# Attention heads phase: moving the denominator add to GpSimd and the product-sum evacuation to ScalarE

A Trainium2 kernel in raw Bass, reviewed for correctness before it was run.

## The reference

~~~python
import numpy as np
import jax
import jax.numpy as jnp
def _softmax(x, axis=-1):
    return jax.nn.softmax(x, axis=axis)
def _gelu(x):
    return jax.nn.gelu(x, approximate=True)
def _silu(x):
    return jax.nn.silu(x)
def _sigmoid(x):
    return jax.nn.sigmoid(x)
def _layernorm(x, axis=-1, eps=1e-05):
    m = jnp.mean(x, axis=axis, keepdims=True)
    v = jnp.var(x, axis=axis, keepdims=True)
    return (x - m) / jnp.sqrt(v + eps)
def _scatter_add(tgt, idx, src, axis=0):
    return tgt.at[idx].add(src)
def _segment_sum(src, seg, n):
    return jax.ops.segment_sum(src, seg, n)
kernel_name = 'mk_gnn_ffn_d2_gnn_r16_7dde6c'
def setup_inputs(seed: int=0):
    np.random.seed(seed)
    _w = jnp.asarray
    def _rec_inputs():
        import jax
        import jax.numpy as jnp
        _gk = jax.random.key(seed)
        x = -0.0003713 + 1 * jax.random.normal(jax.random.fold_in(_gk, 1), (3125, 256), jnp.float32)
        _s = jax.random.randint(jax.random.fold_in(_gk, 2), (50000,), 0, 3125, jnp.int32)
        _d = jax.random.randint(jax.random.fold_in(_gk, 3), (50000,), 0, 3125, jnp.int32)
        _loop = jnp.arange(3125, dtype=jnp.int32)
        src = jnp.concatenate([_s, _d, _loop])
        dst = jnp.concatenate([_d, _s, _loop])
        _o = jnp.argsort(dst, stable=True)
        src = src[_o]
        dst = dst[_o]
        edge_attr_8 = 0.000735704 + 1.0001 * jax.random.normal(jax.random.fold_in(_gk, 12), (103125, 8), jnp.float32)
        return (x, src, dst, edge_attr_8)
    x, src, dst, edge_attr_8 = _rec_inputs()
    def _L0_gnn_setup():
        import jax, jax.numpy as jnp
        import numpy as np
        from jax.ops import segment_max, segment_sum
        N_NODES = 3125
        N_EDGES = 50000
        IN_CH = 256
        HEADS = 8
        OUT_CH = 32
        NEG_SLOPE = 0.2
        EPS = 1e-16
        key = jax.random.key(seed)
        k1, k2, k3, k4, k5 = jax.random.split(key, 5)
        x = jax.random.normal(k1, (N_NODES, IN_CH), dtype=jnp.float32)
        edge_index = jax.random.randint(k2, (2, N_EDGES), 0, N_NODES, dtype=jnp.int64)
        W = jax.random.normal(k3, (HEADS * OUT_CH, IN_CH), dtype=jnp.float32) * (1.0 / np.sqrt(IN_CH))
        a_left = jax.random.normal(k4, (HEADS, OUT_CH), dtype=jnp.float32) * (1.0 / np.sqrt(OUT_CH))
        a_right = jax.random.normal(k5, (HEADS, OUT_CH), dtype=jnp.float32) * (1.0 / np.sqrt(OUT_CH))
        return {'x': x, 'edge_index': edge_index, 'W': W, 'a_left': a_left, 'a_right': a_right}
    _L0_gnn_all = _L0_gnn_setup()
    _L0_gnn_in = {k: v for k, v in _L0_gnn_all.items() if k in ('W', 'a_left', 'a_right')}
    del _L0_gnn_all
    def _L0_ffn_setup():
        import jax, jax.numpy as jnp
        import numpy as np
        D_MODEL = 256
        N_EXPERTS = 16
        HIDDEN = 512
        SCALE = 0.02
        key = jax.random.key(seed)
        ks = jax.random.split(key, 5)
        x = jax.random.normal(ks[0], (4, 512, D_MODEL), dtype=jnp.float32)
        gate_w = jax.random.normal(ks[1], (D_MODEL, N_EXPERTS), dtype=jnp.float32) * SCALE
        gate_b = jnp.zeros((N_EXPERTS,), dtype=jnp.float32)
        w1 = jax.random.normal(ks[2], (N_EXPERTS, D_MODEL, HIDDEN), dtype=jnp.float32) * SCALE
        w2 = jax.random.normal(ks[3], (N_EXPERTS, D_MODEL, HIDDEN), dtype=jnp.float32) * SCALE
        w3 = jax.random.normal(ks[4], (N_EXPERTS, HIDDEN, D_MODEL), dtype=jnp.float32) * SCALE
        return {'x': x, 'gate_w': gate_w, 'gate_b': gate_b, 'w1': w1, 'w2': w2, 'w3': w3}
    _L0_ffn_all = _L0_ffn_setup()
    _L0_ffn_in = {k: v for k, v in _L0_ffn_all.items() if k in ('gate_w', 'gate_b', 'w1', 'w2', 'w3')}
    del _L0_ffn_all
    def _L1_gnn_setup():
        import jax, jax.numpy as jnp
        import numpy as np
        N = 1250
        E = 20000
        D_IN = 256
        D_H = 256
        D_E = 8
        NEG_SLOPE = 0.2
        def gat_conv(x, src, dst, W, a_src, a_dst, b):
            h = x @ W
            s = h @ a_src
            d = h @ a_dst
            alpha = jax.nn.leaky_relu(s[src] + d[dst], NEG_SLOPE)
            n = h.shape[0]
            m = jax.ops.segment_max(alpha, dst, num_segments=n)
            ex = jnp.exp(alpha - m[dst])
            denom = jax.ops.segment_sum(ex, dst, num_segments=n)
            w = ex / (denom[dst] + 1e-16)
            out = jax.ops.segment_sum(h[src] * w[:, None], dst, num_segments=n)
            return out + b
        key = jax.random.key(seed)
        ks = jax.random.split(key, 12)
        x = jax.random.normal(ks[0], (N, D_IN), jnp.float32)
        edge_index = jax.random.randint(ks[1], (2, E), 0, N, dtype=jnp.int32)
        edge_attr = jax.random.normal(ks[2], (E, D_E), jnp.float32)
        batch = jnp.zeros((N,), jnp.int32)
        def gat_params(k, d_in):
            k1, k2, k3 = jax.random.split(k, 3)
            W = jax.random.normal(k1, (d_in, D_H), jnp.float32) * (1.0 / np.sqrt(d_in))
            a_s = jax.random.normal(k2, (D_H,), jnp.float32) * 0.1
            a_d = jax.random.normal(k3, (D_H,), jnp.float32) * 0.1
            b = jnp.zeros((D_H,), jnp.float32)
            return (W, a_s, a_d, b)
        W1, as1, ad1, b1 = gat_params(ks[3], D_IN)
        W2, as2, ad2, b2 = gat_params(ks[4], D_H)
        W3, as3, ad3, b3 = gat_params(ks[5], D_H)
        return dict(x=x, edge_index=edge_index, edge_attr=edge_attr, batch=batch, W1=W1, as1=as1, ad1=ad1, b1=b1, W2=W2, as2=as2, ad2=ad2, b2=b2, W3=W3, as3=as3, ad3=ad3, b3=b3)
    _L1_gnn_all = _L1_gnn_setup()
    _L1_gnn_in = {k: v for k, v in _L1_gnn_all.items() if k in ('W1', 'as1', 'ad1', 'b1', 'W2', 'as2', 'ad2', 'b2', 'W3', 'as3', 'ad3', 'b3')}
    del _L1_gnn_all
    def _L1_ffn_setup():
        import jax, jax.numpy as jnp
        import numpy as np
        B, S, D = (8, 256, 256)
        H = 4 * D
        CAPACITY = 0.5
        key = jax.random.key(seed)
        ks = jax.random.split(key, 6)
        x = jax.random.normal(ks[0], (B, S, D), dtype=jnp.float32)
        attention_mask = jnp.zeros((B, 1, 1, S), dtype=jnp.float32)
        wr = jax.random.normal(ks[1], (D, 1), dtype=jnp.float32) * 0.02
        br = jnp.zeros((1,), dtype=jnp.float32)
        w1 = jax.random.normal(ks[2], (D, H), dtype=jnp.float32) * 0.02
        b1 = jnp.zeros((H,), dtype=jnp.float32)
        w2 = jax.random.normal(ks[3], (H, D), dtype=jnp.float32) * 0.02
        b2 = jnp.zeros((D,), dtype=jnp.float32)
        return {'x': x, 'attention_mask': attention_mask, 'wr': wr, 'br': br, 'w1': w1, 'b1': b1, 'w2': w2, 'b2': b2}
    _L1_ffn_all = _L1_ffn_setup()
    _L1_ffn_in = {k: v for k, v in _L1_ffn_all.items() if k in ('attention_mask', 'wr', 'br', 'w1', 'b1', 'w2', 'b2')}
    del _L1_ffn_all
    return {'x': x, 'src': src, 'dst': dst, 'edge_attr_8': edge_attr_8, 'L0_gnn_W': _L0_gnn_in['W'], 'L0_gnn_a_left': _L0_gnn_in['a_left'], 'L0_gnn_a_right': _L0_gnn_in['a_right'], 'L0_ffn_gate_w': _L0_ffn_in['gate_w'], 'L0_ffn_gate_b': _L0_ffn_in['gate_b'], 'L0_ffn_w1': _L0_ffn_in['w1'], 'L0_ffn_w2': _L0_ffn_in['w2'], 'L0_ffn_w3': _L0_ffn_in['w3'], 'L1_gnn_W1': _L1_gnn_in['W1'], 'L1_gnn_as1': _L1_gnn_in['as1'], 'L1_gnn_ad1': _L1_gnn_in['ad1'], 'L1_gnn_b1': _L1_gnn_in['b1'], 'L1_gnn_W2': _L1_gnn_in['W2'], 'L1_gnn_as2': _L1_gnn_in['as2'], 'L1_gnn_ad2': _L1_gnn_in['ad2'], 'L1_gnn_b2': _L1_gnn_in['b2'], 'L1_gnn_W3': _L1_gnn_in['W3'], 'L1_gnn_as3': _L1_gnn_in['as3'], 'L1_gnn_ad3': _L1_gnn_in['ad3'], 'L1_gnn_b3': _L1_gnn_in['b3'], 'L1_ffn_attention_mask': _L1_ffn_in['attention_mask'], 'L1_ffn_wr': _L1_ffn_in['wr'], 'L1_ffn_br': _L1_ffn_in['br'], 'L1_ffn_w1': _L1_ffn_in['w1'], 'L1_ffn_b1': _L1_ffn_in['b1'], 'L1_ffn_w2': _L1_ffn_in['w2'], 'L1_ffn_b2': _L1_ffn_in['b2']}
def reference(x, src, dst, edge_attr_8, L0_gnn_W, L0_gnn_a_left, L0_gnn_a_right, L0_ffn_gate_w, L0_ffn_gate_b, L0_ffn_w1, L0_ffn_w2, L0_ffn_w3, L1_gnn_W1, L1_gnn_as1, L1_gnn_ad1, L1_gnn_b1, L1_gnn_W2, L1_gnn_as2, L1_gnn_ad2, L1_gnn_b2, L1_gnn_W3, L1_gnn_as3, L1_gnn_ad3, L1_gnn_b3, L1_ffn_attention_mask, L1_ffn_wr, L1_ffn_br, L1_ffn_w1, L1_ffn_b1, L1_ffn_w2, L1_ffn_b2):
    import jax
    import jax.numpy as jnp
    def _L0_gnn_ref(x, edge_index, W, a_left, a_right):
        import jax, jax.numpy as jnp
        import numpy as np
        from jax.ops import segment_max, segment_sum
        N_NODES = 3125
        N_EDGES = 50000
        IN_CH = 256
        HEADS = 8
        OUT_CH = 32
        NEG_SLOPE = 0.2
        EPS = 1e-16
        N = x.shape[0]
        H, C = (HEADS, OUT_CH)
        loops = jnp.arange(N, dtype=edge_index.dtype)
        src = jnp.concatenate([edge_index[0], loops])
        dst = jnp.concatenate([edge_index[1], loops])
        Wh = (x @ W.T).reshape(N, H, C)
        e_left = jnp.einsum('nhc,hc->nh', Wh, a_left)
        e_right = jnp.einsum('nhc,hc->nh', Wh, a_right)
        e = e_left[src] + e_right[dst]
        e = jnp.where(e >= 0, e, NEG_SLOPE * e)
        e_max = segment_max(e, dst, num_segments=N)
        e_max = jnp.where(jnp.isfinite(e_max), e_max, 0.0)
        e_exp = jnp.exp(e - e_max[dst])
        denom = segment_sum(e_exp, dst, num_segments=N)
        alpha = e_exp / (denom[dst] + EPS)
        out = segment_sum(Wh[src] * alpha[:, :, None], dst, num_segments=N)
        return out.reshape(N, H * C)
    def _L0_ffn_ref(x, gate_w, gate_b, w1, w2, w3):
        import jax, jax.numpy as jnp
        import numpy as np
        D_MODEL = 256
        N_EXPERTS = 16
        HIDDEN = 512
        SCALE = 0.02
        n_experts = w1.shape[0]
        logits = jnp.einsum('bsd,de->bse', x, gate_w) + gate_b
        probs = jax.nn.softmax(logits, axis=-1)
        top_probs, top_idx = jax.lax.top_k(probs, 2)
        top_probs = top_probs / jnp.sum(top_probs, axis=-1, keepdims=True)
        dispatch = jnp.sum(jax.nn.one_hot(top_idx, n_experts, dtype=x.dtype) * top_probs[..., None], axis=-2)
        h1 = jnp.einsum('bsd,edh->bseh', x, w1)
        h2 = jnp.einsum('bsd,edh->bseh', x, w2)
        hidden = jax.nn.silu(h1) * h2
        expert_out = jnp.einsum('bseh,eho->bseo', hidden, w3)
        return jnp.einsum('bseo,bse->bso', expert_out, dispatch)
    def _L1_gnn_ref(x, edge_index, edge_attr, batch, W1, as1, ad1, b1, W2, as2, ad2, b2, W3, as3, ad3, b3):
        import jax, jax.numpy as jnp
        import numpy as np
        N = 1250
        E = 20000
        D_IN = 256
        D_H = 256
        D_E = 8
        NEG_SLOPE = 0.2
        def gat_conv(x, src, dst, W, a_src, a_dst, b):
            h = x @ W
            s = h @ a_src
            d = h @ a_dst
            alpha = jax.nn.leaky_relu(s[src] + d[dst], NEG_SLOPE)
            n = h.shape[0]
            m = jax.ops.segment_max(alpha, dst, num_segments=n)
            ex = jnp.exp(alpha - m[dst])
            denom = jax.ops.segment_sum(ex, dst, num_segments=n)
            w = ex / (denom[dst] + 1e-16)
            out = jax.ops.segment_sum(h[src] * w[:, None], dst, num_segments=n)
            return out + b
        norms = jnp.linalg.norm(x, axis=1, keepdims=True)
        norms = jnp.where(norms == 0, 1e-08, norms)
        x = x / norms
        loop = jnp.arange(N, dtype=edge_index.dtype)
        src = jnp.concatenate([edge_index[0], loop])
        dst = jnp.concatenate([edge_index[1], loop])
        x = jax.nn.gelu(gat_conv(x, src, dst, W1, as1, ad1, b1), approximate=False)
        x = jax.nn.gelu(gat_conv(x, src, dst, W2, as2, ad2, b2), approximate=False)
        x = jax.nn.gelu(gat_conv(x, src, dst, W3, as3, ad3, b3), approximate=False)
        return x
    def _L1_ffn_ref(x, attention_mask, wr, br, w1, b1, w2, b2):
        import jax, jax.numpy as jnp
        import numpy as np
        B, S, D = (8, 256, 256)
        H = 4 * D
        CAPACITY = 0.5
        b, s, d = x.shape
        weights = (jnp.einsum('bsd,do->bso', x, wr) + br)[..., 0]
        k = max(1, int(CAPACITY * s))
        kk = k - 1 if k > 1 else 1
        _, idx = jax.lax.top_k(weights, k)
        sel_idx = idx[:, :kk]
        sel = jnp.take_along_axis(x, sel_idx[:, :, None], axis=1)
        h = jax.nn.gelu(jnp.einsum('bkd,dh->bkh', sel, w1) + b1)
        y = jnp.einsum('bkh,hd->bkd', h, w2) + b2
        w_sel = jnp.take_along_axis(weights, sel_idx, axis=1)
        y = y * w_sel[..., None]
        batch_idx = jnp.arange(b)[:, None]
        processed = jnp.zeros_like(x).at[batch_idx, sel_idx].set(y)
        return processed + x
    edge_index = jnp.stack([src, dst])
    batch0 = jnp.zeros((3125,), jnp.int32)
    x = x + _L0_gnn_ref(_layernorm(x, axis=-1), edge_index, L0_gnn_W, L0_gnn_a_left, L0_gnn_a_right)
    x = x + _L0_ffn_ref(_layernorm(x, axis=-1)[None], L0_ffn_gate_w, L0_ffn_gate_b, L0_ffn_w1, L0_ffn_w2, L0_ffn_w3)[0]
    x = x + _L1_gnn_ref(_layernorm(x, axis=-1), edge_index, edge_attr_8, batch0, L1_gnn_W1, L1_gnn_as1, L1_gnn_ad1, L1_gnn_b1, L1_gnn_W2, L1_gnn_as2, L1_gnn_ad2, L1_gnn_b2, L1_gnn_W3, L1_gnn_as3, L1_gnn_ad3, L1_gnn_b3)
    x = x + _L1_ffn_ref(_layernorm(x, axis=-1)[None], L1_ffn_attention_mask, L1_ffn_wr, L1_ffn_br, L1_ffn_w1, L1_ffn_b1, L1_ffn_w2, L1_ffn_b2)[0]
    return x
_drawn_inputs = setup_inputs
def setup_inputs(seed=0):
    import zlib
    import numpy as np
    out = dict(_drawn_inputs(seed))
    spreads = {'L0_ffn_gate_b': (0.0, 0.754),
     'L1_gnn_b1': (0.0, 0.658),
     'L1_gnn_b2': (0.0, 0.302),
     'L1_gnn_b3': (0.0, 0.1),
     'L1_ffn_b1': (0.0, 0.8),
     'L1_ffn_b2': (0.0, 0.682)}
    factors = {'L0_ffn_gate_w': 3.738,
     'L0_ffn_w1': 3.483,
     'L0_ffn_w2': 3.447,
     'L0_ffn_w3': 3.437,
     'L1_gnn_W1': 8.0,
     'L1_gnn_as1': 8.0,
     'L1_gnn_ad1': 8.0,
     'L1_gnn_W2': 4.389,
     'L1_gnn_as2': 8.0,
     'L1_gnn_ad2': 8.0,
     'L1_gnn_as3': 8.0,
     'L1_gnn_ad3': 8.0,
     'L1_ffn_wr': 3.729,
     'L1_ffn_w1': 4.712,
     'L1_ffn_w2': 4.41}
    for name, (base, spread) in spreads.items():
        noise = np.random.default_rng([zlib.crc32(name.encode()), seed]).standard_normal(out[name].shape)
        drawn = base * np.exp(spread * noise) if base else spread * noise
        out[name] = jnp.asarray(drawn.astype(out[name].dtype))
    for name, factor in factors.items():
        out[name] = (out[name] * factor).astype(out[name].dtype)
    return out
~~~

## The kernel before

This version passed the check below.

Parts that the change does not touch are left out, as marked.

~~~python
import numpy as np
import concourse.bass as bass
from concourse import mybir
from contextlib import ExitStack
F32 = mybir.dt.float32
BF16 = mybir.dt.bfloat16
I32 = mybir.dt.int32
ALU = mybir.AluOpType
ACT = mybir.ActivationFunctionType
AX = mybir.AxisListType
P = 128
N = 3125
D = 256
E = 103125
HEADS, CH = 8, 32
NB = -(-N // P)
NP = NB * P
DL = 16
SA, SC = 8, 392
NS = SA * SC
assert NS >= N and DL * SA == P
WIN = NP // DL
WPB = P // DL
RUN = 40
assert WIN % RUN == 0
ET = -(-E // P)
EC = -(-ET // P)
GROUP = 6
ECOL = ET + GROUP
SLOPE = 0.2
PAD = 4000.0
BIG = 1024.0
NEG = -1.0e30
WQ, WPQ = 2, WIN // 2
HG = P // CH
PASSES = HEADS // HG
FULL = N // P
PART = 5
NPART = NB // PART
EXTRA = N - FULL * P
assert NPART * PART == NB and EXTRA > 0
def new_semaphore(nc, g, name):
    s = nc.alloc_semaphore(name)
# ... lines 44 to 62 left out
def edges_nodes_phase(nc, g, src, dst, x_in, w, a_l, a_r, hx, spare):
    with ExitStack() as ctx:
        sb = lambda n, s, d=F32: ctx.enter_context(nc.sbuf_tensor(n, s, d))
        sem = lambda n: new_semaphore(nc, g, n)
        NK = -(-ET // GROUP) - 1
# ... lines 68 to 81 left out
        psT = [ctx.enter_context(nc.psum_tensor(f"psT{i}", [P, 512], F32)) for i in range(2)]
# ... lines 83 to 88 left out
        R = D + 2 * HEADS
        NL = -(-HEADS * NB // P)
        LR = HEADS * NB // NL
# ... lines 92 to 103 left out
        A = sb("p0_A", [P, 2, 2 * HEADS])
# ... lines 105 to 107 left out
        psX = [ctx.enter_context(nc.psum_tensor(f"p0_x{i}", [P, 512], F32)) for i in range(2)]
        psH = [ctx.enter_context(nc.psum_tensor(f"p0_h{i}", [P, 512], F32)) for i in range(2)]
        psW = [ctx.enter_context(nc.psum_tensor(f"p0_w{i}", [P, 512], F32)) for i in range(2)]
# ... lines 111 to 117 left out
        def _(sp):
# ... lines 119 to 128 left out
            for i, v_ in enumerate((a_l, a_r)):
                fl = v_.rearrange("h c -> (h c)")
                for h in range(HEADS):
                    k, j = h // heads_per_half, h % heads_per_half
                    sp.dma_start(A[j * CH:(j + 1) * CH, k, i * HEADS + h:i * HEADS + h + 1],
                                 fl[h * CH:(h + 1) * CH].rearrange("(p o) -> p o", o=1)).then_inc(s_a, 16)
            sp.wait_ge(s_mm, 1)
            for k in range(2):
                for q in range(EC):
# ... lines 138 to 155 left out
        def _(pool):
            io = lambda o, pat, base, cm: nc.gpsimd.iota(o, pat, base=base, channel_multiplier=cm,
                                                         allow_small_or_imprecise_dtypes=True).then_inc(s_ci, 1)
            nc.gpsimd.memset(A[:, :, :], 0.0).then_inc(s_z, 1)
            nc.gpsimd.memset(g["ident"][:, :], 0.0).then_inc(s_ci, 1)
            pool.wait_ge(s_ci, 1)
            nc.gpsimd.affine_select(out=g["ident"][:, :], in_=g["ident"][:, :], compare_op=ALU.not_equal,
# ... lines 163 to 171 left out
            io(g["first"][:, :], [[-P, WIN]], 0, 0)
            nc.gpsimd.memset(srcT[:, ET:ECOL], PAD).then_inc(s_ci, 1)
            nc.gpsimd.memset(dstT[:, ET:ECOL], PAD).then_inc(s_ci, 1)
        @block.tensor
        def _(pe):
# ... lines 177 to 221 left out
        def _(act):
# ... lines 223 to 232 left out
            for k, o in enumerate((srcT, dstT)):
                for q in range(EC):
                    n = k * EC + q
                    r = min(P, ET - q * P)
                    act.wait_ge(s_T, n + 1)
                    nc.scalar.activation(o[:, q * P:q * P + r], psT[n % 2][:, 0:r], ACT.Copy).then_inc(s_Tc, 1)
            def root(p):
                part = slice(p * PART, (p + 1) * PART)
# ... lines 241 to 243 left out
            for k in range(2):
                act.wait_ge(s_wT, k + 1)
                nc.scalar.activation(wT[:, k, :], psW[k][:, 0:D], ACT.Copy).then_inc(s_wTc, 1)
            act.wait_ge(s_wTc, 2)
            for k in range(2):
                nc.scalar.activation(wx[:, k, 0:D], wT[:, k, :], ACT.Copy).then_inc(s_wx, 1)
            for k in range(2):
                act.wait_ge(s_wa, k + 1)
                nc.scalar.activation(wx[:, k, D + HEADS:R], psW[k][:, D:D + HEADS], ACT.Copy, scale=-1.0).then_inc(s_wx, 1)
                nc.scalar.activation(wx[:, k, D:D + HEADS], psW[k][:, D + HEADS:D + 2 * HEADS], ACT.Copy,
                                     scale=1.0 - SLOPE).then_inc(s_wx, 1)
            def copy_x(b):
# ... lines 256 to 258 left out
                nc.scalar.activation(xT[:, b % 2, :, :].rearrange("p k n -> p (k n)"), psX[b % 2][:, 0:2 * P],
                                     ACT.Copy).then_inc(s_xc, 1)
            def copy_h(b):
                act.wait_ge(s_h, b + 1)
                nc.scalar.activation(hx[:, b, :], psH[b % 2][:, 0:R], ACT.Copy).then_inc(s_hc, 1)
            for p in range(NPART):
                if p + 1 < NPART:
# ... lines 266 to 272 left out
            nc.scalar.activation(le[:, :].rearrange("p (h b) -> p h b", b=NB),
                                 hx[:, :, D + HEADS:R].rearrange("p b h -> p h b"), ACT.Copy).then_inc(s_le, 1)
            for j in range(NL):
                act.wait_ge(s_l, j + 1)
                nc.scalar.activation(lr[:, 0, j, :], psW[j % 2][0:LR, 0:P], ACT.Copy)
                nc.scalar.activation(lr[:, 1, j, :], psW[j % 2][0:LR, 0:P], ACT.Copy, scale=SLOPE).then_inc(s_lc, 1)
        @block.vector
        def _(dve):
# ... lines 281 to 306 left out
            c(nc.vector.tensor_reduce(tmm[:, 0, :], ef[:, 1], AX.X, ALU.min))
            nc.vector.tensor_reduce(tmm[:, 1, :], ef[:, 1], AX.X, ALU.max).then_inc(s_mm, 1)
            deviation(0)
            W = slice(0, WPQ)
# ... lines 311 to 371 left out
LOOP_Q = 25
LOOP_R = (L1_LOOPS // LOOP_Q, (N - L1_LOOPS) // LOOP_Q)
assert sum(LOOP_R) * LOOP_Q == N and max(LOOP_R) <= P
LOOP_STEPS = -(-L1_LOOPS // DL)
# ... lines 376 to 380 left out
def adjacency_phase(nc, g, el, mask):
    with ExitStack() as ctx:
        sb = lambda n, s, d=F32: ctx.enter_context(nc.sbuf_tensor(n, s, d))
        sem = lambda n: new_semaphore(nc, g, n)
        SS, AHEAD, ROWS, LATE, OUT = 4, 3, 10, 2, 4
# ... lines 386 to 403 left out
        ps = [ctx.enter_context(nc.psum_tensor(f"cnt{i}", [P, 512], F32)) for i in range(4)]
        pm = [ctx.enter_context(nc.psum_tensor(f"maskrow{i}", [P, 512], F32)) for i in range(OUT)]
# ... lines 406 to 413 left out
        LANDED = -(-LOOP_STEPS // ROWS)
        LOOP_AT = 120
# ... lines 416 to 465 left out
        def _(pe):
# ... lines 467 to 493 left out
            def combine(w0, j):
# ... lines 495 to 498 left out
                nc.tensor.matmul(o, identb[:, :], miss[:, j % ROWS, :], start=False, stop=True,
                                 skip_group_check=True).then_inc(s_sum, 1)
            pe.wait_ge(s_k, 6)
            blocks(pe, windows)
        @block.gpsimd
        def _(pool):
# ... lines 505 to 512 left out
            pool.wait_ge(s_lexp, 1)
            nc.gpsimd.tensor_scalar(lv[:, 2, :], lv[:, 1, :], 1.0, None, ALU.add).then_inc(s_lone, 1)
            pool.wait_ge(s_lln, 1)
            nc.gpsimd.tensor_scalar(lv[:, 3, :], lv[:, 2, :], -1.0, None, ALU.mult).then_inc(s_lneg, 1)
            pool.wait_ge(s_lneg, 1)
            pool.dma_start(diag, loop(3), allow_slow_non_contiguous=True).then_inc(s_lout, 16)
# ... lines 519 to 524 left out
        def _(act):
            act.sem_inc(s_log, 4)
            act.sem_inc(s_maskA, OUT)
            def stage(w):
# ... lines 529 to 531 left out
                nc.scalar.activation(stA[:, w % SS, :], g["codes"][:, 0, bass.ds(lo, GROUP)], ACT.Identity,
                                     bias=first[:, bass.ds(w, 1)])
                nc.scalar.activation(stC[:, w % SS, :], g["codes"][:, 1, bass.ds(lo, GROUP)], ACT.Copy).then_inc(s_st, 1)
            def copy_row(w):
                act.wait_ge(s_sum, w + 1)
                nc.scalar.activation(logc[:, w % ROWS, :], pm[w % OUT][:, 0:SC], ACT.Copy).then_inc(s_maskA, 1)
            for w in range(AHEAD):
                stage(w)
# ... lines 540 to 570 left out
DROP_Q = 15
DROP_R = (N - L1_LOOPS) // DROP_Q
assert DROP_R * DROP_Q == N - L1_LOOPS and DROP_R <= P
@phase
def node_phase(nc, g, name, xt, x_in=None, y=None, y_in=None, x_out=None, xn_out=None, xn_store=None,
               gelu=False, layernorm=True, x_tile=None, gate=None, s_kept=None):
    with ExitStack() as ctx:
        sb = lambda n, s, d=F32: ctx.enter_context(nc.sbuf_tensor(f"{name}_{n}", s, d))
        sem = lambda n: new_semaphore(nc, g, f"{name}_{n}")
        ps = [ctx.enter_context(nc.psum_tensor(f"{name}_ps{i}", [P, 512], F32)) for i in range(4)]
# ... lines 581 to 600 left out
        def _(sp):
# ... lines 602 to 604 left out
            if layernorm:
# ... lines 606 to 616 left out
                if x_out is not None:
                    sp.wait_ge(s_sum, sums)
                    store_nodes(sp, x, x_out, s_out)
                if xn_store is not None:
                    for p in range(NPART):
                        sp.wait_ge(s_n, (p + 1) * PART)
                        sp.dma_start(xn_store[p * PART * P:(p + 1) * PART * P, :].rearrange("(b p) f -> p b f", p=P),
                                     xn[:, p * PART:(p + 1) * PART, :]).then_inc(s_out, 16)
                if x_out is not None and s_kept is None:
                    sp.wait_ge(s_out, 32 + (16 * NPART if xn_store is not None else 0))
        @block.vector
        def _(dve):
            c = Chain(dve, s_c)
            def add(p):
                part = slice(p * PART, (p + 1) * PART)
                dve.wait_ge(s_in[p], 16 if p < NPART - 1 else 32)
                if y is not None:
                    if y_in is not None:
                        dve.wait_ge(s_yin[p], 16)
                    if gelu:
                        dve.wait_ge(s_gelu, p + 1)
                    nc.vector.tensor_tensor(x[:, part, :], x[:, part, :], y[:, part, :], ALU.add).then_inc(s_sum, 1)
            def stats(p):
                if sums:
                    dve.wait_ge(s_sum, (p + 1) * (sums // NPART))
                for b in range(p * PART, (p + 1) * PART):
                    c(nc.vector.bn_stats(st[:, b, :], x[:, b, :]))
# ... lines 644 to 675 left out
        def _(act):
# ... lines 677 to 680 left out
            def copies(p):
                for b in range(p * PART, (p + 1) * PART):
                    act.wait_ge(s_T, b + 1)
                    nc.scalar.activation(xt[:, :, b * P:(b + 1) * P],
                                         ps[b % 4][:, 0:2 * P].rearrange("p (k n) -> p k n", k=2), ACT.Copy).then_inc(s_xt, 1)
            if layernorm:
                for p in range(NPART):
# ... lines 688 to 694 left out
        def _(pe):
# ... lines 696 to 702 left out
            for b in range(NB):
# ... lines 704 to 712 left out
                last.then_inc(s_T, 1)
                if gate is not None and b >= 2:
                    gating(b - 2)
            if gate is not None:
                gating(NB - 2)
                gating(NB - 1)
TG = [7, 6, 6, 6]
T0 = [sum(TG[:i]) for i in range(4)]
CUT = T0[2] * P
assert sum(TG) * P >= NS > (sum(TG) - 1) * P
@phase
def heads_phase(nc, g, hx, el, mask, y_dram):
    with ExitStack() as ctx:
        sb = lambda n, s, d=F32: ctx.enter_context(nc.sbuf_tensor(f"hd_{n}", s, d))
        sem = lambda n: new_semaphore(nc, g, f"hd_{n}")
# ... lines 728 to 730 left out
        nm = sb("negmax", [P, 3])
        den = sb("den", [P, 3, HG, 2])
        rden = sb("rden", [P, 3, HG])
        spare = sb("spare", [1, 1])
        oT = sb("sumsT", [P, HG, P])
        fold = sb("fold", [P, CH])
        y = sb("y_stage", [P, 3, P])
        psT = [ctx.enter_context(nc.psum_tensor(f"hd_psT{i}", [P, 1024], F32)) for i in range(2)]
        psO = [ctx.enter_context(nc.psum_tensor(f"hd_psO{i}", [P, 512], F32)) for i in range(3)]
        psY = ctx.enter_context(nc.psum_tensor("hd_psY", [P, 512], F32))
        names = ("s_leaky", "s_nm", "s_exp", "s_turned", "s_copied", "s_products", "s_sum", "s_rden", "s_y", "s_oT", "s_yT",
                 "s_fold", "s_loop_in", "s_loop_exp", "s_loop_plus_one", "s_loop_ln", "s_loop_new", "s_loop_out", "s_loop_kept")
        s_lk, s_nm, s_ex, s_T, s_ev, s_mm, s_sum, s_rd, s_y, s_oT, s_yT, s_fold, s_lin, s_lexp, s_lone, s_lln, s_lneg, s_lout, s_lkept = (
            sem(n) for n in names)
        s_mask = [sem(f"s_mask{i}") for i in range(2)]
# ... lines 746 to 748 left out
        BLOCKS = PASSES * NB
        UNITS = BLOCKS * HG
        CG = P // CH
        LOOP_UNIT = 6
        assert LOOP_UNIT + 1 < HG * (L1_LOOPS // P - 2)
        halves = (slice(0, CUT), slice(CUT, NS))
        def load_el(eng, q, h, i):
            rows = (g["el_dram"], g["el_slope_dram"])[i]
            eng.dma_start(el[:, h, i, :], rows[q * HG + h:q * HG + h + 1, 0:NS].broadcast_to([P, NS])).then_inc(s_el[h], 16)
        @block.sync
        def _(sp):
            for B in range(2, BLOCKS):
                sp.wait_ge(s_nm, (B - 1) * HG)
                b = B % NB
                if B == L1_LOOPS // P:
                    sp.wait_ge(s_lout, 16)
                sp.dma_start(mask[:, B % 2, :], g["mask_dram"][b * P:(b + 1) * P, :]).then_inc(s_mask[B % 2], 16)
                if b == 0:
                    for h in range(HG):
                        sp.wait_ge(s_lk, (B - 1) * HG + h + 1)
                        load_el(sp, B // NB, h, 0)
                        load_el(sp, B // NB, h, 1)
        @block.gpsimd
        def _(pool):
            diag = diagonal(g, L1_LOOPS, LOOP_R[1], LOOP_Q)
            loop = lambda i: lv[:, i, :].rearrange("p (q o) -> p q o", o=1)
            pool.dma_start(loop(0), diag, allow_slow_non_contiguous=True).then_inc(s_lin, 16)
            pool.wait_ge(s_lin, 16)
            pool.dma_start(g["diag_dram"][L1_LOOPS:N].rearrange("(r q) -> r q", q=LOOP_Q), lv[:, 0, :]).then_inc(s_lkept, 16)
            pool.wait_ge(s_lexp, 1)
            nc.gpsimd.tensor_scalar(lv[:, 2, :], lv[:, 1, :], 1.0, None, ALU.add).then_inc(s_lone, 1)
            pool.wait_ge(s_lln, 1)
            nc.gpsimd.tensor_scalar(lv[:, 3, :], lv[:, 2, :], -1.0, None, ALU.mult).then_inc(s_lneg, 1)
            pool.wait_ge(s_lneg, 1)
            pool.dma_start(diag, loop(3), allow_slow_non_contiguous=True).then_inc(s_lout, 16)
            pool.wait_ge(s_lkept, 16)
            for B in range(BLOCKS):
                q, b = B // NB, B % NB
                pool.wait_ge(s_y, B + 1)
                nc.gpsimd.dma_start(y_dram[b * P:(b + 1) * P, q * P:(q + 1) * P], y[:, B % 3, :]).then_inc(s_store[B % 3], 16)
            for i in range(3):
                pool.wait_ge(s_store[i], 16 * len(range(i, BLOCKS, 3)))
        @block.scalar
        def _(act):
            def exps(u, j):
                B, k = u // HG, u % HG
                if j == 0:
                    act.wait_ge(s_nm, u + 1)
                    if k == 0 and B >= 3:
                        act.wait_ge(s_y, B - 2)
                nc.scalar.activation(sc[:, u % 3, halves[j]], sc[:, u % 3, halves[j]], ACT.Exp, scale=-1.0,
                                     bias=nm[:, u % 3:u % 3 + 1], accum_out=den[:, B % 3, k, j:j + 1]).then_inc(s_ex, 1)
            def copy_out(u, gi):
                n = u * 4 + gi
                act.wait_ge(s_T, n + 1)
                if n >= 2:
                    act.wait_ge(s_mm, n - 1)
                w = TG[gi] * P
                nc.scalar.activation(pT[:, gi % 2, 0:w], psT[gi % 2][:, 0:w], ACT.Copy).then_inc(s_ev, 1)
            exps(0, 0)
            exps(0, 1)
            for u in range(UNITS):
                if u == LOOP_UNIT:
                    act.wait_ge(s_lin, 16)
                    nc.scalar.activation(lv[:, 1, :], lv[:, 0, :], ACT.Exp, scale=-1.0).then_inc(s_lexp, 1)
                if u == LOOP_UNIT + 1:
                    act.wait_ge(s_lone, 1)
                    nc.scalar.activation(lv[:, 2, :], lv[:, 2, :], ACT.Ln).then_inc(s_lln, 1)
                for gi in range(4):
                    copy_out(u, gi)
                    if gi % 2 == 1 and u + 1 < UNITS:
                        exps(u + 1, gi // 2)
        @block.vector
        def _(dve):
            nc.vector.tensor_reduce(fold[:, :], g["ident"][:, :].rearrange("p (j c) -> p c j", c=CH), AX.X,
                                    ALU.add).then_inc(s_fold, 1)
            def maxima(u):
                B, h, c = u // HG, u % HG, u % 3
                q, b = B // NB, B % NB
                if h == 0 and B >= 2:
                    dve.wait_ge(s_mask[B % 2], 16 * (B // 2))
                if b == 0 and q:
                    dve.wait_ge(s_el[h], 32 * q)
                if u >= 3:
                    dve.wait_ge(s_T, 4 * (u - 2))
                o = D + q * HG + h
                nc.vector.scalar_tensor_tensor(sc[:, c, :], el[:, h, 0, :], hx[:, b, o:o + 1], el[:, h, 1, :],
                                               ALU.subtract, ALU.min).then_inc(s_lk, 1)
                dve.wait_ge(s_lk, u + 1)
                nc.vector.memset(spare[:, :], 0.0)
                nc.vector.tensor_tensor_reduce(out=sc[:, c, :], in0=sc[:, c, :], in1=mask[:, B % 2, :],
                                               scale=1.0, scalar=3.0e38, op0=ALU.add, op1=ALU.min,
                                               accum_out=nm[:, c:c + 1]).then_inc(s_nm, 1)
            def sums(B):
                i = B % 3
                dve.wait_ge(s_ex, (B + 1) * HG * 2)
                nc.vector.tensor_tensor(rden[:, i, :], den[:, i, :, 0], den[:, i, :, 1], ALU.add).then_inc(s_sum, 1)
                dve.wait_ge(s_sum, B + 1)
                nc.vector.reciprocal(rden[:, i, :], rden[:, i, :]).then_inc(s_rd, 1)
                dve.wait_ge(s_mm, (B + 1) * HG * 4)
                nc.vector.tensor_copy(oT[:, :, :].rearrange("p h n -> p (h n)"), psO[i][:, 0:HG * P]).then_inc(s_oT, 1)
            def rows(B):
                i = B % 3
                dve.wait_ge(s_yT, B + 1)
                dve.wait_ge(s_rd, B + 1)
                if B >= 3:
                    dve.wait_ge(s_store[i], 16 * (B // 3))
                nc.vector.tensor_tensor(y[:, i, :].rearrange("p (h c) -> p h c", h=HG),
                                        psY[:, 0:P].rearrange("p (h c) -> p h c", h=HG),
                                        rden[:, i, :].rearrange("p (h o) -> p h o", o=1).broadcast_to([P, HG, CH]),
                                        ALU.mult).then_inc(s_y, 1)
            maxima(0)
            maxima(1)
            for u in range(UNITS):
                if u + 2 < UNITS:
                    maxima(u + 2)
                if u % HG == 0 and u:
                    sums(u // HG - 1)
                elif u % HG == 1 and u > HG:
                    rows(u // HG - 1)
            sums(BLOCKS - 1)
            rows(BLOCKS - 1)
        @block.tensor
        def _(pe):
            pe.wait_ge(s_fold, 1)
            def transposes(n):
                u, gi = n // 4, n % 4
                if gi % 2 == 0:
                    pe.wait_ge(s_ex, u * 2 + gi // 2 + 1)
                if n >= 2:
                    pe.wait_ge(s_ev, n - 1)
                for t in range(TG[gi]):
                    c0 = (T0[gi] + t) * P
                    r = min(P, NS - c0)
                    last = nc.tensor.transpose(psT[gi % 2][0:r, t * P:(t + 1) * P], sc[:, u % 3, c0:c0 + r], g["ident"][:, :])
                last.then_inc(s_T, 1)
            def products(n):
                u, gi = n // 4, n % 4
                B, h = u // HG, u % HG
                pe.wait_ge(s_ev, n + 1)
                if gi == 0 and h == 0 and B >= 3:
                    pe.wait_ge(s_y, B - 2)
                c0 = (B // NB * HG + h) * CH
                for t in range(TG[gi]):
                    tt = T0[gi] + t
                    r = min(P, NS - tt * P)
                    cg = tt % CG
                    last = nc.tensor.matmul(psO[B % 3][cg * CH:(cg + 1) * CH, h * P:(h + 1) * P], hx[0:r, tt, c0:c0 + CH],
                                            pT[0:r, gi % 2, t * P:(t + 1) * P], start=tt < CG, stop=tt >= sum(TG) - CG)
                last.then_inc(s_mm, 1)
            def transpose_sums(B):
                pe.wait_ge(s_oT, B + 1)
                for h in range(HG):
                    last = nc.tensor.matmul(psY[:, h * CH:(h + 1) * CH], oT[:, h, :], fold[:, :], start=True, stop=True)
                last.then_inc(s_yT, 1)
            transposes(0)
            for n in range(UNITS * 4):
                if n + 1 < UNITS * 4:
                    transposes(n + 1)
                products(n)
                if n % (4 * HG) == 3 and n > 4 * HG:
                    transpose_sums(n // (4 * HG) - 1)
            transpose_sums(BLOCKS - 1)
R1 = D + 2
LAYERS = 3
LAST_GROUPS = (5, 10, 15, 20, 23, NB)
@phase
def node_project_phase(nc, g, x_in, x, wx, hx, el, mask):
    with ExitStack() as ctx:
        sb = lambda n, s, d=F32: ctx.enter_context(nc.sbuf_tensor(f"np_{n}", s, d))
        sem = lambda n: new_semaphore(nc, g, f"np_{n}")
        st = sb("st", [P, NB, 6])
        mv = sb("mv", [P, NB, 2])
        rs = sb("rs", [P, 4, NB])
        xT = sb("xT", [P, 2, 2, P])
        psX = [ctx.enter_context(nc.psum_tensor(f"np_x{i}", [P, 512], F32)) for i in range(2)]
        psH = [ctx.enter_context(nc.psum_tensor(f"np_h{i}", [P, 512], F32)) for i in range(2)]
        psE = [ctx.enter_context(nc.psum_tensor(f"np_e{i}", [P, 512], F32)) for i in range(2)]
# ... lines 927 to 932 left out
        GROUPS = (slice(0, 2 * PART), slice(2 * PART, NB))
# ... lines 934 to 1010 left out
        def _(act):
# ... lines 1012 to 1017 left out
            def copy_x(b):
# ... lines 1019 to 1021 left out
                nc.scalar.activation(xT[:, b % 2, :, :].rearrange("p k n -> p (k n)"), psX[b % 2][:, 0:2 * P],
                                     ACT.Copy).then_inc(s_xc, 1)
            def copy_el(b):
                act.wait_ge(s_e, b + 1)
                w = min(P, NS - b * P)
                e = psE[b % 2][:, 0:w]
                nc.scalar.activation(el[:, 0, b * P:b * P + w], e, ACT.Copy)
                nc.scalar.activation(el[:, 1, b * P:b * P + w], e, ACT.Copy, scale=SLOPE).then_inc(s_ec, 1)
            first, second = GROUPS
            root(first, 1)
# ... lines 1032 to 1072 left out
def layers_phase(nc, g, wx, hx, el, mask, y_last, x1, x, xt, wt, a):
    with ExitStack() as ctx:
        sb = lambda n, s, d=F32: ctx.enter_context(nc.sbuf_tensor(f"ly_{n}", s, d))
        sem = lambda n: new_semaphore(nc, g, f"ly_{n}")
# ... lines 1077 to 1087 left out
        psT = [ctx.enter_context(nc.psum_tensor(f"ly_psT{i}", [P, 1024], F32)) for i in range(2)]
        psO = [ctx.enter_context(nc.psum_tensor(f"ly_psO{i}", [P, 512], F32)) for i in range(2)]
        psX = ctx.enter_context(nc.psum_tensor("ly_psX", [P, 512], F32))
        psH = ctx.enter_context(nc.psum_tensor("ly_psH", [P, 512], F32))
# ... lines 1092 to 1110 left out
        LAG = 4
# ... lines 1112 to 1118 left out
        BLOCKS = LAYERS * NB
        EARLY = NB - 2
# ... lines 1121 to 1140 left out
        def _(dve):
# ... lines 1142 to 1176 left out
            def sums(B):
                c = B % 3
                dve.wait_ge(s_ex, 2 * B + 2)
                nc.vector.tensor_tensor(rden[:, c:c + 1], den[:, c, 0:1], den[:, c, 1:2], ALU.add).then_inc(s_sum, 1)
                dve.wait_ge(s_sum, B + 1)
                nc.vector.reciprocal(rden[:, c:c + 1], rden[:, c:c + 1]).then_inc(s_rd, 1)
                dve.wait_ge(s_rd, 2 * B + 1)
                dve.wait_ge(s_has, B + 1)
                nc.vector.tensor_tensor(rden[:, c:c + 1], rden[:, c:c + 1], has[:, c:c + 1], ALU.mult).then_inc(s_rd, 1)
            def rows(B):
                l, b, c = B // NB, B % NB, B % 3
                if B == 0:
                    dve.wait_ge(s_bias, 16 * LAYERS)
                dve.wait_ge(s_rd, 2 * B + 2)
                dve.wait_ge(s_mm, 4 * B + 4)
                if l < LAYERS - 1:
                    out = yb[:, B % 2, :]
# ... lines 1194 to 1197 left out
                nc.vector.scalar_tensor_tensor(out, psO[B % 2][:, 0:D], rden[:, c:c + 1], bb[:, l, :],
                                               ALU.mult, ALU.add).then_inc(s_y, 1)
            def copy_x(B):
                dve.wait_ge(s_xT, B + 1)
# ... lines 1202 to 1305 left out
        def _(act):
            def exps(B, j):
                c = B % 3
                if j == 0:
                    act.wait_ge(s_nm, B + 1)
                    if B >= 3:
                        act.wait_ge(s_y, B - 2)
                nc.scalar.activation(sc[:, c, halves[j]], sc[:, c, halves[j]], ACT.Exp, scale=-1.0,
                                     bias=nm[:, c:c + 1], accum_out=den[:, c, j:j + 1]).then_inc(s_ex, 1)
            def copy_out(B, gi):
                n = B * 4 + gi
                act.wait_ge(s_T, n + 1)
                if n >= 2:
                    act.wait_ge(s_mm, n - 1)
                w = TG[gi] * P
                nc.scalar.activation(pT[:, gi % 2, 0:w], psT[gi % 2][:, 0:w], ACT.Copy).then_inc(s_ev, 1)
            def gelu(B):
                act.wait_ge(s_y, B + 1)
                row = yb[:, B % 2, :] if B // NB < LAYERS - 1 else y_last[:, B % NB, :]
                nc.scalar.activation(row, row, ACT.Gelu).then_inc(s_g, 1)
# ... lines 1326 to 1347 left out
        def _(pe):
            def transposes(n):
                B, gi = n // 4, n % 4
                if gi % 2 == 0:
                    pe.wait_ge(s_ex, 2 * B + gi // 2 + 1)
                if n >= 2:
                    pe.wait_ge(s_ev, n - 1)
# ... lines 1355 to 1359 left out
            def products(n):
                B, gi = n // 4, n % 4
                pe.wait_ge(s_ev, n + 1)
                if gi == 0 and B >= 2:
                    pe.wait_ge(s_y, B - 1)
                for t in range(TG[gi]):
                    tt = T0[gi] + t
                    r = min(P, NS - tt * P)
                    last = nc.tensor.matmul(psO[B % 2][:, 0:D], pT[0:r, gi % 2, t * P:(t + 1) * P], hx[B // NB % 2][0:r, tt, 0:D],
                                            start=tt == 0, stop=tt == sum(TG) - 1)
                last.then_inc(s_mm, 1)
            def transpose_x(B):
                pe.wait_ge(s_g, B + 1)
# ... lines 1373 to 1428 left out
XE, HID = 16, 512
CT = 5
NCH = NB // CT
HALF = CT * P // 2
assert NCH * CT == NB and HALF <= 512
HB = HID // P
NT = (2 * N + XE * (P - 1)) // P
assert NT % 2 == 0
NPAIR = NT // 2
@phase
def router_phase(nc, g, ps, gb, xn_rows, s_kept, n_kept, tok, wgt, tile_e, spare, w3, wx, a):
    with ExitStack() as ctx:
        sb = lambda n, s, d=F32: ctx.enter_context(nc.sbuf_tensor(f"rt_{n}", s, d))
        sem = lambda n: new_semaphore(nc, g, f"rt_{n}")
# ... lines 1443 to 1474 left out
        psv = ctx.enter_context(nc.psum_tensor("rt_ps_inverse", [P, 512], F32))
        back = sb("slot_source", [P, 2, NT])
        empty = sb("slot_empty", [P, NT])
        dv = ctx.enter_context(nc.sbuf_tensor("rt_loops", [DROP_R, DROP_Q], F32))
# ... lines 1479 to 1482 left out
        psW = [ctx.enter_context(nc.psum_tensor(f"rt_w{i}", [P, 512], F32)) for i in range(2)]
# ... lines 1484 to 1486 left out
        psw = ctx.enter_context(nc.psum_tensor("rt_ps_within", [P, 512], F32))
        pst = ctx.enter_context(nc.psum_tensor("rt_ps_total", [P, 512], F32))
# ... lines 1489 to 1493 left out
        IOTAS = 9
# ... lines 1495 to 1515 left out
        def _(pool):
            iota = lambda out, pattern, base=0, cm=0: nc.gpsimd.iota(out, pattern, base=base, channel_multiplier=cm,
                                                                     allow_small_or_imprecise_dtypes=True).then_inc(s_io, 1)
            nc.gpsimd.memset(before[:, :], 1.0).then_inc(s_one, 1)
            iota(io[:, :, :], [[0, NB], [1, XE]])
            iota(floor[:, :, :], [[0, XE], [P, NB]])
# ... lines 1522 to 1564 left out
        def _(act):
            act.wait_ge(s_z, 1)
            nc.scalar.activation(lg[:, :, :], lg[:, :, :], ACT.Exp).then_inc(s_e, 1)
            def weights(l):
                for k in range(2):
                    act.wait_ge(s_wT, 2 * l + k + 1)
                    if l:
                        act.wait_ge(s_wa, 2 * l)
                    nc.scalar.activation(wT[:, k, :], psW[k][:, 0:D], ACT.Copy).then_inc(s_wTc, 1)
                for k in range(2):
                    act.wait_ge(s_wa, 2 * l + k + 1)
                    nc.scalar.activation(wx[l][:, k, D:D + 1], psW[k][:, D + 1:D + 2], ACT.Copy, scale=1.0 - SLOPE).then_inc(s_wx, 1)
                    nc.scalar.activation(wx[l][:, k, D + 1:R1], psW[k][:, D:D + 1], ACT.Copy, scale=-1.0).then_inc(s_wx, 1)
            for l in range(LAYERS):
                weights(l)
# ... lines 1580 to 1658 left out
def routed_nodes_phase(nc, g, x_in, y_dram, x1, xn1, tok, wgt, tile_e, w3, wx, a):
    with ExitStack() as ctx:
        tile = lambda n, s: ctx.enter_context(nc.sbuf_tensor(f"rn_{n}", s, F32))
        s_stored = new_semaphore(nc, g, "rn_s_stored")
# ... lines 1663 to 1665 left out
        logits = ctx.enter_context(nc.psum_tensor("rn_ps_logits", [P, 512], F32))
        with ExitStack() as first:
            xt = first.enter_context(nc.sbuf_tensor("xt1", [P, 2, NP], F32))
            y = first.enter_context(nc.sbuf_tensor("y1", [P, NB, D], F32))
            gw = first.enter_context(nc.sbuf_tensor("gate_w", [P, 2, XE], F32))
# ... lines 1671 to 1674 left out
def moe_phase(nc, g, tile_e, tok, wgt, xn_rows, x_rows, w3, a):
    with ExitStack() as ctx:
        sb = lambda n, s, d=F32: ctx.enter_context(nc.sbuf_tensor(f"moe_{n}", s, d))
        sem = lambda n: new_semaphore(nc, g, f"moe_{n}")
        WS = XE // 2
# ... lines 1680 to 1684 left out
        ps1 = [ctx.enter_context(nc.psum_tensor(f"moe_ps_h1_{i}", [P, 512], F32)) for i in range(2)]
        ps2 = [ctx.enter_context(nc.psum_tensor(f"moe_ps_h2_{i}", [P, 512], F32)) for i in range(2)]
        psx = ctx.enter_context(nc.psum_tensor("moe_ps_xT", [P, 512], F32))
        pso = [ctx.enter_context(nc.psum_tensor(f"moe_o{i}", [P, 512], F32)) for i in range(2)]
# ... lines 1689 to 1708 left out
        def _(pool):
# ... lines 1710 to 1719 left out
            for t in range(NT):
# ... lines 1721 to 1723 left out
                if t:
                    pool.wait_ge(s_y, t)
                    add_rows(t - 1)
            pool.wait_ge(s_y, NT)
            add_rows(NT - 1)
            pool.wait_ge(s_st, 16 * NT)
        @block.tensor
        def _(pe):
# ... lines 1732 to 1744 left out
            def outputs(t):
                e = expert(pe, t)
                pe.wait_ge(s_hid, t + 1)
                if t >= 2:
                    pe.wait_ge(s_y, t - 1)
                for m in range(HB):
                    last = nc.tensor.matmul(pso[t % 2][:, 0:D], hid[:, t % 2, m * P:(m + 1) * P],
# ... lines 1752 to 1776 left out
        def _(dve):
# ... lines 1778 to 1780 left out
            def copy_y(t):
                dve.wait_ge(s_o, t + 1)
                if t >= 2:
                    dve.wait_ge(s_st, 16 * (t - 1))
                nc.vector.tensor_scalar(y[:, t % 2, :], pso[t % 2][:, 0:D], wgt[:, t:t + 1], None, ALU.mult).then_inc(s_y, 1)
            copy_x(0)
            for t in range(NT):
# ... lines 1788 to 1795 left out
MH = 1024
MB = MH // P
KK = N // 2 - 1
assert int(0.5 * N) - 1 == KK
@phase
def mod_phase(nc, g, xt, ff, res, wt, a, out):
    with ExitStack() as ctx:
        sb = lambda n, s, d=F32: ctx.enter_context(nc.sbuf_tensor(f"mod_{n}", s, d))
        sem = lambda n: new_semaphore(nc, g, f"mod_{n}")
# ... lines 1805 to 1815 left out
        WCHUNKS = -(-NB // 4)
        tmp = sb("tmp", [P, 2, D])
        ps1 = [ctx.enter_context(nc.psum_tensor(f"mod_h{i}", [P, 512], F32)) for i in range(4)]
        pso = [ctx.enter_context(nc.psum_tensor(f"mod_o{i}", [P, 512], F32)) for i in range(2)]
        psw = [ctx.enter_context(nc.psum_tensor(f"mod_psw{i}", [P, 512], F32)) for i in range(2)]
# ... lines 1821 to 1839 left out
        def _(pool):
            nc.gpsimd.memset(low[:, :], 1.0).then_inc(s_k, 1)
            nc.gpsimd.memset(up[:, :], 1.0).then_inc(s_k, 1)
            pool.wait_ge(s_k, 2)
            nc.gpsimd.affine_select(out=low[:, :], in_=low[:, :], compare_op=ALU.is_gt, fill=0.0, base=0,
# ... lines 1845 to 1886 left out
        def _(act):
            for c in range(WCHUNKS):
                act.wait_ge(s_w, c + 1)
                cols = slice(4 * c * P, min(4 * c + 4, NB) * P)
                nc.scalar.activation(row[:, cols], psw[c % 2][:, 0:cols.stop - cols.start], ACT.Copy).then_inc(s_row, 1)
            act.wait_ge(s_in, 32)
            def hidden(c):
# ... lines 1894 to 1901 left out
            def outputs(c):
                for o in range(c * CT, (c + 1) * CT):
                    act.wait_ge(s_o, o + 1)
                    nc.scalar.activation(ff[:, o, :], pso[o % 2][:, 0:D], ACT.Copy).then_inc(s_ff, 1)
            for c in range(NCH):
                hidden(c)
# ... lines 1908 to 1946 left out
def program(nc, a, out):
    g = {"semaphores": []}
    with ExitStack() as ctx:
        sb = lambda n, s, d=F32: ctx.enter_context(nc.sbuf_tensor(n, s, d))
        dram = lambda n, s: nc.dram_tensor(n, s, F32).ap()
# ... lines 1952 to 1961 left out
        with ExitStack() as s:
            sbh = lambda n, sh: s.enter_context(nc.sbuf_tensor(n, sh, F32))
# ... lines 1964 to 1966 left out
            with ExitStack() as early:
                sbe = lambda n, sh, d=F32: early.enter_context(nc.sbuf_tensor(n, sh, d))
# ... lines 1969 to 1981 left out
        with nc.sbuf_tensor("moe_w3", [P, XE, HB, D], F32) as w3:
# ... lines 1983 to 1989 left out
        with ExitStack() as s:
            sbl = lambda n, sh: s.enter_context(nc.sbuf_tensor(n, sh, F32))
# ... lines 1992 to 1997 left out
_INS = ["x", "src", "dst", "L0_gnn_W", "L0_gnn_a_left", "L0_gnn_a_right", "L0_ffn_gate_w", "L0_ffn_gate_b", "L0_ffn_w1",
# ... lines 1999 to 2001 left out
def kernel(**inputs):
# ... lines 2003 to 2006 left out
    for name in _INS:
        a = np.ascontiguousarray(inputs[name])
        arrays[f"in_{name}"] = a
        args[name] = nc.dram_tensor(f"in_{name}", a.shape, mybir.dt.from_np(a.dtype), kind="ExternalInput").ap()
    o = nc.dram_tensor("out_0", (N, D), F32, kind="ExternalOutput").ap()
# ... lines 2012 to 2015 left out
~~~

## The change

The change takes two pieces of per-block work off the Vector engine in `heads_phase`. GpSimd now adds the two halves of each softmax denominator (`halves_added`), and ScalarE now copies the accumulated products from PSUM into `oT` (`copy_sums`). The Vector engine keeps the maxima, the reciprocal and the final scaling. Orderings that came from Vector program order become explicit waits on `s_y` and `s_yT`.

~~~diff
--- before.py
+++ after.py
@@ -774,8 +774,15 @@
             loop = lambda i: lv[:, i, :].rearrange("p (q o) -> p q o", o=1)
             pool.dma_start(loop(0), diag, allow_slow_non_contiguous=True).then_inc(s_lin, 16)
             pool.wait_ge(s_lin, 16)
             pool.dma_start(g["diag_dram"][L1_LOOPS:N].rearrange("(r q) -> r q", q=LOOP_Q), lv[:, 0, :]).then_inc(s_lkept, 16)
+            def halves_added(B):
+                i = B % 3
+                pool.wait_ge(s_ex, (B + 1) * HG * 2)
+                if B >= 3:
+                    pool.wait_ge(s_y, B - 2)
+                nc.gpsimd.tensor_tensor(rden[:, i, :], den[:, i, :, 0], den[:, i, :, 1], ALU.add).then_inc(s_sum, 1)
+            halves_added(0)
             pool.wait_ge(s_lexp, 1)
             nc.gpsimd.tensor_scalar(lv[:, 2, :], lv[:, 1, :], 1.0, None, ALU.add).then_inc(s_lone, 1)
             pool.wait_ge(s_lln, 1)
             nc.gpsimd.tensor_scalar(lv[:, 3, :], lv[:, 2, :], -1.0, None, ALU.mult).then_inc(s_lneg, 1)
@@ -783,8 +790,10 @@
             pool.dma_start(diag, loop(3), allow_slow_non_contiguous=True).then_inc(s_lout, 16)
             pool.wait_ge(s_lkept, 16)
             for B in range(BLOCKS):
                 q, b = B // NB, B % NB
+                if B + 1 < BLOCKS:
+                    halves_added(B + 1)
                 pool.wait_ge(s_y, B + 1)
                 nc.gpsimd.dma_start(y_dram[b * P:(b + 1) * P, q * P:(q + 1) * P], y[:, B % 3, :]).then_inc(s_store[B % 3], 16)
             for i in range(3):
                 pool.wait_ge(s_store[i], 16 * len(range(i, BLOCKS, 3)))
@@ -804,8 +813,13 @@
                 if n >= 2:
                     act.wait_ge(s_mm, n - 1)
                 w = TG[gi] * P
                 nc.scalar.activation(pT[:, gi % 2, 0:w], psT[gi % 2][:, 0:w], ACT.Copy).then_inc(s_ev, 1)
+            def copy_sums(B):
+                act.wait_ge(s_mm, (B + 1) * HG * 4)
+                if B:
+                    act.wait_ge(s_yT, B)
+                nc.scalar.activation(oT[:, :, :].rearrange("p h n -> p (h n)"), psO[B % 3][:, 0:HG * P], ACT.Copy).then_inc(s_oT, 1)
             exps(0, 0)
             exps(0, 1)
             for u in range(UNITS):
                 if u == LOOP_UNIT:
@@ -815,10 +829,13 @@
                     act.wait_ge(s_lone, 1)
                     nc.scalar.activation(lv[:, 2, :], lv[:, 2, :], ACT.Ln).then_inc(s_lln, 1)
                 for gi in range(4):
                     copy_out(u, gi)
+                    if gi == 2 and u % HG == 0 and u:
+                        copy_sums(u // HG - 1)
                     if gi % 2 == 1 and u + 1 < UNITS:
                         exps(u + 1, gi // 2)
+            copy_sums(BLOCKS - 1)
         @block.vector
         def _(dve):
             nc.vector.tensor_reduce(fold[:, :], g["ident"][:, :].rearrange("p (j c) -> p c j", c=CH), AX.X,
                                     ALU.add).then_inc(s_fold, 1)
@@ -840,14 +857,10 @@
                                                scale=1.0, scalar=3.0e38, op0=ALU.add, op1=ALU.min,
                                                accum_out=nm[:, c:c + 1]).then_inc(s_nm, 1)
             def sums(B):
                 i = B % 3
-                dve.wait_ge(s_ex, (B + 1) * HG * 2)
-                nc.vector.tensor_tensor(rden[:, i, :], den[:, i, :, 0], den[:, i, :, 1], ALU.add).then_inc(s_sum, 1)
                 dve.wait_ge(s_sum, B + 1)
                 nc.vector.reciprocal(rden[:, i, :], rden[:, i, :]).then_inc(s_rd, 1)
-                dve.wait_ge(s_mm, (B + 1) * HG * 4)
-                nc.vector.tensor_copy(oT[:, :, :].rearrange("p h n -> p (h n)"), psO[i][:, 0:HG * P]).then_inc(s_oT, 1)
             def rows(B):
                 i = B % 3
                 dve.wait_ge(s_yT, B + 1)
                 dve.wait_ge(s_rd, B + 1)
@@ -897,8 +910,10 @@
                                             pT[0:r, gi % 2, t * P:(t + 1) * P], start=tt < CG, stop=tt >= sum(TG) - CG)
                 last.then_inc(s_mm, 1)
             def transpose_sums(B):
                 pe.wait_ge(s_oT, B + 1)
+                if B:
+                    pe.wait_ge(s_y, B)
                 for h in range(HG):
                     last = nc.tensor.matmul(psY[:, h * CH:(h + 1) * CH], oT[:, h, :], fold[:, :], start=True, stop=True)
                 last.then_inc(s_yT, 1)
             transposes(0)
~~~

## The check

The check is the build for the chip, then a run in the instruction-level simulator with its race detector on. The run must end, and the outputs must be finite and agree with the reference within bounds. The ways it can end:

A. it passes
B. a data race: two accesses to the same memory (SBUF, PSUM or DRAM) that nothing orders, a PSUM bank conflict among them
C. a semaphore race: a wait that different increments can meet, or an increment or clear that is not ordered with a wait and can change what the wait sees
D. deadlock or hang: instructions wait on each other for ever, whether the build finds the cycle, the simulator stops, or the run times out
E. NaN or inf turns up in an output or on the way
F. wrong values: finite, but they differ from the reference by more than the check allows
G. a read of memory that was never written or still holds another tile's data, or an access out of bounds
H. the build refuses the kernel: no space, an operand or instruction that the hardware rules do not allow, or a check of the builder such as low-precision accumulation
I. the chip stops the program with an error

## The review, before the run

Constants: `HG` = 4, `NB` = 25, `BLOCKS` = 50, `UNITS` = 200, four transpose groups per unit. Per block, `s_ex` gains 8 and `s_mm` gains 16.

**psY, where an implicit order was lost.** DVE used to run `rows(B-1)` before it copied `oT` for B, so `s_oT` also proved that `psY` had been read. ScalarE now raises `s_oT`, which proves nothing about `psY`. The new `pe.wait_ge(s_y, B)` in `transpose_sums(B)` restores the order. `rows(B)` waits for `s_yT >= B+1`.

**oT.** ACT writes it and PE reads it. `copy_sums(B)` waits `s_yT >= B`, so `transpose_sums(B-1)` has finished. PE waits `s_oT >= B+1`.

**psO.** `copy_sums(B)` waits `s_mm >= 16(B+1)`. PE reuses the bank at block B+3 after `s_y >= B+1`, and PE has itself waited on `s_oT` for B by then. While ACT reads `psO[B % 3]`, PE is in block B+1, a different bank. Banks: `psT` 4, `psO` 3, `psY` 1, which is 8.

**den.** ACT overwrites a slot at block B after `s_y >= B-2`. The chain is GpSimd add(B-3), `s_sum`, reciprocal, `s_rd`, `rows(B-3)`, `s_y`. The read waits `s_ex >= 8(B+1)`, which covers all eight accumulator outputs, so nothing unwritten is read.

**rden.** GpSimd writes slot i for B after `s_y >= B-2`, so `rows(B-3)` has read it and the older reciprocal is done. DVE waits `s_sum >= B+1` before the in-place reciprocal, and `rows` waits `s_rd`.

**Waits removed from DVE.** `maxima(u)` does not need the old `s_ex` wait. It waits `s_T >= 4(u-2)`, and those transposes waited for both exponentials of unit u-3, so reuse of `sc` and `nm` is ordered. DVE no longer touches `psO`, so dropping `s_mm` is safe.

**Counts.** `s_sum`: one before the loop plus 49 inside it is 50. `s_oT`: u = 4, 8, …, 196 gives 49, plus the last call is 50. `s_rd`, `s_yT` and `s_y` stay at 50. Each has one incrementing engine.

**Deadlock, the place with least trust: GpSimd's new program order.**
- `halves_added(0)` needs only `s_ex >= 8`. ACT reaches that at u = 2, before its loop `Exp` at u = 6. At u = 7 ACT waits `s_lone`, and GpSimd is free to give it.
- `halves_added(1)` follows the loop-value chain (u = 6 and 7). DVE needs it only at u = 8, having already issued `maxima(10)`, so ACT cannot starve before u = 7.
- In general, `sums(B)` at DVE u = 4B+4 needs GpSimd past the store of B-2, hence `rows(B-2)`, run at u = 4B-3. It also needs exponentials through unit 4B+3, whose maxima ran by u = 4B+1.
- The store of B now also waits for the exponentials of B+1. Its maxima end with `maxima(4B+7)`, issued just before `rows(B)`. Apart from GpSimd's own waits at the end, only `rows(B+3)` waits for that store.
- `copy_sums(B-1)` at ACT u = 4B, after group 2, finds `s_mm` already satisfied, because `copy_out(4B, 2)` waited for 16B+1. It needs `transpose_sums(B-2)`, a block earlier on PE.
- `transpose_sums(B-1)` sits at PE n = 16B+3. It needs that copy, issued before the group 3 copy which `products(n)` needs anyway, and `rows(B-2)`, which is earlier still.
- Tail: `halves_added(49)` runs before the wait for `s_y >= 49`. ACT's last copy follows product 800, then PE, DVE and the final store proceed in a line.

**Operands.** The GpSimd add uses only SBUF fp32, [128, 4], input step 2; the Trainium skill's "PSUM" page bars GpSimd from PSUM, and neither tensor is there. The ScalarE copy moves 512 fp32 columns from one bank to SBUF, shapes equal.

**Numerics.** It is the same fp32 add and a plain fp32 copy.

Chances: A 94%, B 2%, C 1%, D 1%, E 0.3%, F 0.7%, G 0.3%, H 0.5%, I 0.2%.

Forecast: A.

## The result

The version passed the check. It also gave the right result on a Trainium2 chip.

## An earlier try

An earlier version of this change failed with a data race:

~~~text
PsumBankConflict: PSUM bank conflict (core 0): PE WRITE(hd_psY) and the earlier DVE READ(hd_psY) both use PSUM bank 7, partitions 0-31, and nothing orders them: the earlier instruction is DVE instruction #2433 and engine PE is only synchronized with DVE instructions through #2432. Two engines may not access one 2048-byte PSUM bank within the same 32-partition quadrant at the same time, reads included and whether or not their bytes overlap (here partitions 0-127 on DVE and 0-127 on PE): the bank is one single-ported RAM per partition and the hardware does not arbitrate. On trn2 the NEFF runs to completion and NRT reports TRAINIUM_NC_ERROR_TYPE_PSUM_COLLISION (NRT_EXEC_COMPLETED_WITH_ERR, code 1004), a colliding read can return corrupted data and a colliding Activation or DVE write is mostly dropped; measured for every pairing of a PE write, an Activation read or write and a DVE read or write in one block, clean across quadrants and across banks. Order the two with a semaphore wait, or put them on different banks. (neuron-cc's scheduler fences such pairs, in a pass concourse does not run; Tile serializes the accesses to each PSUM bank.)
[cut]
~~~

From that version to this one:

~~~diff
--- before.py
+++ after.py
@@ -905,18 +905,20 @@
                 for t in range(TG[gi]):
                     tt = T0[gi] + t
                     r = min(P, NS - tt * P)
                     cg = tt % CG
                     last = nc.tensor.matmul(psO[B % 3][cg * CH:(cg + 1) * CH, h * P:(h + 1) * P], hx[0:r, tt, c0:c0 + CH],
                                             pT[0:r, gi % 2, t * P:(t + 1) * P], start=tt < CG, stop=tt >= sum(TG) - CG)
                 last.then_inc(s_mm, 1)
             def transpose_sums(B):
                 pe.wait_ge(s_oT, B + 1)
+                if B:
+                    pe.wait_ge(s_y, B)
                 for h in range(HG):
                     last = nc.tensor.matmul(psY[:, h * CH:(h + 1) * CH], oT[:, h, :], fold[:, :], start=True, stop=True)
                 last.then_inc(s_yT, 1)
             transposes(0)
             for n in range(UNITS * 4):
                 if n + 1 < UNITS * 4:
                     transposes(n + 1)
                 products(n)
                 if n % (4 * HG) == 3 and n > 4 * HG:
~~~

## Which parts matter

Each of these was run through the same check:

- the change without its part at lines 844 to 849 (from `dve.wait_ge(s_ex, (B + 1) * HG * 2)`) of the kernel before: failed with a data race ("RaceCondition: Single-core race (core 0) / WRITE(hd_rden) without proper synchronization with prior op WRITE(hd_rden) which is Pool instruction #36, but this WRITE is only synchronized with Pool instructions through #33. / Prior Instruction I-17971 :  PL TensorTensor wait:S[hd_s_exp]>=8 out=[dt.float32@hd_rden_set:[[12, 128], [1, 4]]] in=[dt.float32@hd_den_set:[[24, 128], [2, 4]], dt.float32@hd_den_set+1:[[24, 128], [2, 4]]] op=AluOpType.add  update:S[hd_s_sum]++1")

## Why

**psY decides.** PE writes `psY` in `transpose_sums(B)` and DVE reads it in `rows(B-1)`. Before the change, DVE ran `rows(B-1)` and only later copied `oT` for B, so `pe.wait_ge(s_oT, B + 1)` also proved that the read was over. Now ScalarE raises `s_oT`, and that proof is gone. The two lines `if B:` / `pe.wait_ge(s_y, B)` replace it, because `rows(B-1)` is the instruction that brings `s_y` to B.

The earlier try differs by exactly these two lines and failed: "PE WRITE(hd_psY) and the earlier DVE READ(hd_psY) both use PSUM bank 7".

**The uncovered trip can be counted out.**
- `rows(B-1)` runs in DVE iteration u = 4B+1.
- For B ≤ 48, `transpose_sums(B)` comes after PE step n = 16B+19, where `transposes(16B+20)` has already waited for the first exponential of unit 4B+5.
- ScalarE started it only after `s_nm >= 4B+6`, and DVE issues that `maxima` in iteration 4B+3, later than `rows(B-1)`. These trips were ordered by accident.
- For B = 49, the last maxima is unit 199. It is issued in DVE iteration 197, directly before `rows(48)`, and no maxima follows. PE is therefore ordered through the last instruction of `maxima(199)`, and the next DVE instruction is the read.

The tool says "DVE instruction #2433" against "only synchronized with DVE instructions through #2432". That fits this adjacent pair.

**A slip in the other direction.** `pe.wait_ge(s_y, B + 1)` would hang. In code order PE would wait in `transpose_sums(B)` before its matmuls, while `rows(B)` on DVE waits for `s_yT >= B+1` from those matmuls (not run).

**rden.** It now passes from GpSimd to DVE through `s_sum`, and `dve.wait_ge(s_sum, B + 1)` orders the reciprocal. With lines 844 to 849 kept as they were, GpSimd and DVE both add into `rden`, and the run failed on `WRITE(hd_rden)`. The printed Pool add waits for `hd_s_exp` >= 8, which is block 0. So DVE's add had to go when GpSimd's came. The same run also kept the DVE copy into `oT` beside ScalarE's, but it stopped on `rden` first.

**den.** ScalarE rewrites a slot at block B after `s_y >= B-2`. That value stands behind `rows(B-3)`, the reciprocal, `s_sum` and GpSimd's read of the slot. The read waits for all 8 exponentials of its block.

**psO and oT.** `copy_sums(B)` waits for `s_mm >= 16(B+1)`. PE reuses that `psO` bank at block B+3 behind `s_y >= B+1`, which follows `s_yT` and `s_oT` of block B. For `oT`, PE must be done with block B-1. `act.wait_ge(s_yT, B)` says so, and the `s_mm` wait implies it too, since `transpose_sums(B-1)` stands at n = 16B+3, before product 16B+15.

**Progress.** GpSimd's new wait for block B+1 stands before its wait for `s_y` of block B. The maxima it depends on end with `maxima(4B+7)`, issued before `rows(B)`, so DVE does not need that store first. The passing run confirms that nothing waits for ever.

**Not settled.** The `s_y` wait in `halves_added` also looks implied, since the exponentials it waits for were themselves held behind `s_y >= B-2`. No run shown removed it, or the `s_yT` wait in `copy_sums`. Nothing printed shows whether the change saves time.

## On a chip

This version was run on a Trainium2 chip and gave the right result. A correct result is not by itself proof of ordering: the Trainium skill's "PSUM" page says the hardware does not arbitrate a bank collision and that a read near the edge of the overlap can be wrong without the error being raised. The ordering here rests on the code's waits and the race detector; timing on the chip is not shown.

## The review in hindsight

The forecast was right, and the deciding step was the `psY` paragraph: ScalarE now raises `s_oT`, "which proves nothing about `psY`", and `pe.wait_ge(s_y, B)` restores the order. The earlier try confirms it, since without that wait the run failed on exactly this pair.

One detail is missing: the review does not say in which blocks the order was lost. Counting shows that the `s_nm` and `s_ex` chain still covers B ≤ 48, and that only the final `transpose_sums(BLOCKS - 1)` is bare without the new wait. The paragraph did not follow PE's other waits into the tail, where the maxima run out. The verdict did not depend on this, because the wait covers every B from 1 to 49.

It gave the least trust to GpSimd's program order and a possible deadlock. That worry was closed with counts, and the argument held, but the runs shown place the sensitive points in `psY` and `rden`.

## What to carry to other kernels

When an instruction moves to another engine, list every order that its semaphore carried through the old engine's program order, including orders on buffers the instruction does not touch. Here the `oT` copy had also vouched for the read of `psY`, and dropping that raised a bank conflict until a wait on `s_y` was added. Check the last trip on its own, because prefetched work that orders earlier trips stops there. Remove the old engine's copy of the work in the same edit, or two engines write one tile.
